# A change to a kernel

A Trainium2 kernel in raw Bass for eight cores. Each change is traced through the code before it is run; then its result is given, and at the end why.

## The inputs

From the reference program:

~~~python
kernel_name = 'mk_decoder_postln_d2_seqx_r8_bf7d46'
~~~

The reference program's inputs, by name, type and shape, before any split over the cores:

~~~text
x: float32 [32, 128, 128]
ctx_1024: float32 [32, 128, 128]
fside_BxSx4_0: float32 [32, 128, 4]
L0_attn_Wq: float32 [128, 128]
L0_attn_bq: float32 [128]
L0_attn_Wk: float32 [32, 128]
L0_attn_bk: float32 [32]
L0_attn_Wv: float32 [32, 128]
L0_attn_bv: float32 [32]
L0_attn_Wo: float32 [128, 128]
L0_attn_bo: float32 [128]
L0_xattn_Wq: float32 [128, 1024]
L0_xattn_Wk: float32 [128, 1024]
L0_xattn_Wv: float32 [128, 1024]
L0_xattn_Wo: float32 [1024, 128]
L0_ffn_switch_w: float32 [128, 8]
L0_ffn_switch_b: float32 [8]
L0_ffn_w1: float32 [8, 128, 512]
L0_ffn_b1: float32 [8, 512]
L0_ffn_w2: float32 [8, 512, 128]
L0_ffn_b2: float32 [8, 128]
L1_attn_w_qkv: float32 [3072, 128]
L1_attn_w_out: float32 [128, 1024]
L1_attn_b_out: float32 [128]
L1_xattn_Wq: float32 [1024, 128]
L1_xattn_bq: float32 [1024]
L1_xattn_Wk: float32 [1024, 128]
L1_xattn_bk: float32 [1024]
L1_xattn_Wv: float32 [1024, 128]
L1_xattn_bv: float32 [1024]
L1_xattn_Wo: float32 [128, 1024]
L1_xattn_bo: float32 [128]
L1_xattn_Wg: float32 [16, 8]
L1_xattn_bg: float32 [16]
L1_ffn_router_w: float32 [128, 8]
L1_ffn_router_b: float32 [8]
L1_ffn_w1: float32 [8, 128, 512]
L1_ffn_b1: float32 [8, 512]
L1_ffn_w2: float32 [8, 512, 128]
L1_ffn_b2: float32 [8, 128]
~~~

## The kernel

This version passes the check below. Parts that the changes do not touch are left out, as marked.

~~~python
from contextlib import ExitStack
import numpy as np
import concourse.bass as bass
from concourse import mybir
# ... lines 5 to 10 stand in the diff
NCORES = 8
NB = 32 // NCORES
S = 128
D = 128
H = 16
G = 4
HG = H // G
E = 8
F = 512
FC = F // 128
HB = 2
HALVES = NB // HB
# ... lines 23 to 25 left out
NEG = -1e30
TWO_PI_HI = 6.28125
# ... lines 28 to 57 stand in the diff
    (("experts1", 3),),
)
class Core:
    def __init__(self, nc, stack, dram):
        self.nc, self.stack, self.dram = nc, stack, dram
        self.sems = {}
        self.freed = {}
        self.started = self.sem("constants_set")
        self.stored = self.sem("outputs_stored")
        self.bank = [stack.enter_context(nc.psum_tensor(f"bank{i}", [128, 512], F32)) for i in range(8)]
        self.x_all = self.sb("x_all", [128, NB * D])
        self.xT_all = self.sb("xT_all", [128, NB * S])
        self.cT_all = self.sb("cT_all", [128, NB * S])
        self.logits_all = self.sb("logits_all", [128, NB * E])
        self.ident = self.sb("ident", [128, 128])
        self.half_power = self.sb("half_power", [128, HB])
        self.eps_tile = self.sb("eps_tile", [128, HB])
        self.zeros = self.sb("zeros", [128, 1])
        self.quarter_turn = self.sb("quarter_turn", [128, 1])
        self.half = self.sb("half", [128, 1])
        self.dve_mark = self.sb("dve_mark", [128, 1])
        self.att_wo = self.sb("att_wo", [128, H * 64 // 128, D])
# ... lines 80 to 96 stand in the diff
        self.s_x = self.sem("x_loaded")
# ... lines 98 to 104 stand in the diff
        return (stack or self.stack).enter_context(self.nc.sbuf_tensor(name, shape, dt))
    def sem(self, name):
        if name not in self.sems:
            self.sems[name] = self.nc.alloc_semaphore(name)
        return self.sems[name]
    def wait_apart(self, v, sem, value):
        v.wait_ge(sem, value)
        v.tensor_copy(self.dve_mark[:, :], self.eps_tile[:, 0:1])
    def take_banks(self, rank, **of):
# ... lines 114 to 132 stand in the diff
def three_products(pe, out, left, right):
    (lh, ll), (rh, rl) = left, right
# ... lines 135 to 137 left out
def claim(engine, before, *banks):
    freed, rank = before
    for bank in banks:
        users = [r for r in range(rank) if bank in freed.get(r, ())]
        if users:
            engine.wait_ge(*freed[users[-1]][bank])
def broadcast_rows(ap, n):
    return bass.AP(tensor=ap.tensor, offset=ap.offset, ap=[[0, n]] + [list(p) for p in ap.ap])
class Geometry:
    NJ = 8
# ... lines 148 to 162 stand in the diff
        used -= BOXES
# ... lines 164 to 171 stand in the diff
        self.s_dist = core.sem("geo_distance_step")
        self.s_floor = core.sem("geo_floor_step")
        self.s_log = core.sem("geo_logs_ready")
        self.s_diff = core.sem("geo_difference_ready")
        self.s_ang = core.sem("geo_angle_step")
        self.s_abs = core.sem("geo_abs_ready")
        self.s_feat = core.sem("geo_features_ready")
        self.s_out = core.sem("geo_stored")
    def load(self, sp):
        sp.dma_start(self.boxes, self.dram["boxes_wide"]).then_inc(self.s_in, 16)
    def store(self, sp):
        for trig, t in enumerate((self.sines, self.cosines)):
            sp.wait_ge(self.s_feat, trig + 1)
            sp.dma_start(self.emb[:, trig, :, :].rearrange("q p w -> p q w"),
                         t.rearrange("p (q w) -> p q w", q=self.PB)).then_inc(self.s_out, 16)
    def pair(self, t, q):
        return t[:, q * self.W:(q + 1) * self.W]
    def by_pairs(self, t, q, r0, r1):
        return self.pair(t, q)[r0:r1].rearrange("p (n m) -> p n m", n=self.NJ)
    def grid(self, t, q, r0, r1):
        return t[r0:r1, q * S:(q + 1) * S].rearrange("p (a n) -> p a n", a=1).broadcast_to([r1 - r0, self.NJ, S])
    def columns(self, t, q, r0, r1):
# ... lines 194 to 200 stand in the diff
            pool.tensor_tensor(self.size, hi, lo, ALU.subtract)
            pool.tensor_tensor(self.size_j, hi_j, lo_j, ALU.subtract).then_inc(self.s_pre, 1)
            pool.wait_ge(self.s_pre, 1)
            pool.tensor_scalar(self.size, self.size, 1.0, 1.0, ALU.mult, ALU.add)
            pool.tensor_scalar(self.size_j, self.size_j, 1.0, 1.0, ALU.mult, ALU.add).then_inc(self.s_pre, 1)
            pool.tensor_tensor(lo[0:K], lo[0:K], hi[0:K], ALU.add)
            pool.tensor_tensor(lo_j[0:K], lo_j[0:K], hi_j[0:K], ALU.add).then_inc(self.s_pre, 1)
# ... lines 208 to 298 stand in the diff
        self.core, self.bank, self.bias, self.router, self.x_ready = core, bank, bias, router, x_ready
        self.b0, self.done = b0, done
        self.steps = 3 + (bias is not None)
        sb = lambda n, shape: core.sb(f"{name}{b0}_{n}", shape, stack=st)
        self.res = sb("res", [128, D])
        self.stats = sb("stats", [128, 6])
        self.mv = sb("mv", [128, 2])
        self.vpe = sb("vpe", [128, 1])
        self.rstd = sb("rstd", [128, 1])
        sem = lambda n: core.sem(f"{name}_{n}")
        self.out_ready = sem("out_ready")
        self.res_step = sem("res_step")
        self.eps_added = sem("eps_added")
        self.rstd_ready = sem("rstd_ready")
        self.xn_ready = sem("xn_ready")
        self.x_turned = sem("x_turned")
        self.x_moved = sem("x_moved")
        if router is not None:
            self.logits_ready = sem("logits_ready")
            self.logits_moved = sem("logits_moved")
    def before(self, b):
# ... lines 320 to 366 left out
class Phase:
    def __init__(self, tensor=None, scalar=None, vector=None, gpsimd=None):
        self.tensor, self.scalar, self.vector, self.gpsimd = tensor, scalar, vector, gpsimd
def rope_phase(core, st, scratch):
    dram = core.dram
    HD, VW = 8, 32
    sb = lambda n, shape: core.sb(f"rope_{n}", shape, stack=st)
    sem = lambda n: core.sem(f"rope_{n}")
    bank_s, bank_p, bank_o, bank_j = core.bank[0:2], core.bank[2], core.bank[3], core.bank[4:6]
    bank_b, bank_t = core.bank[6], core.bank[7]
# ... lines 377 to 379 left out
    shifted = sb("shifted", [128, 2, HG, S])
# ... lines 381 to 385 left out
    first = sb("first", [128, 2 * 192 + 2 * HD])
# ... lines 387 to 389 left out
    wo, bias = out_w[:, 0:D], out_w[:, D:2 * D]
# ... lines 391 to 395 left out
    raw = sb("raw", [128, HG, S])
# ... lines 397 to 399 left out
    s_prj = [sem("projected0"), sem("projected1")]
# ... lines 401 to 406 left out
    s_shift = sem("shifted")
# ... lines 408 to 413 left out
    s_inv = sem("sums_inverted")
# ... lines 415 to 418 left out
    tail = Tail(core, st, "rope", bank_t, bias[:, :], None, lambda b: (core.s_x, 16 * X_LOADS))
    core.take_banks(0, bank0=(s_shift, G * NB), bank1=(s_shift, G * NB), bank2=(s_pT, G * NB), bank3=(s_raw, NB),
                    bank4=(s_mov[0], 2 * NB), bank5=(s_mov[1], NB), bank6=(s_cTm, NB), bank7=(tail.x_moved, NB))
    FIRST_LOADS = 3
    def load(sp):
        sp.dma_start(core.xT_all[:, :], dram["xT"]).then_inc(s_w, 16)
        sp.dma_start(first[:, :], dram["a0_first"]).then_inc(s_w, 16)
        sp.dma_start(core.ident[:, :], dram["identity"]).then_inc(s_w, 16)
# ... lines 427 to 657 left out
        return quarter
# ... lines 659 to 666 stand in the diff
    B0, BEND = NB * layer, NB * (layer + 1)
    HD, CH, FILLS = 64, 8, 3
    SCALE = float(HD) ** -0.5
    sb = lambda n, shape, dt=F32: core.sb(f"cross{layer}_{n}", shape, dt, stack=st)
    sem = lambda n: core.sem(f"cross_{n}")
    bank_s, bank_p, bank_t = core.bank[0:2], core.bank[2], core.bank[6]
    bank_o = core.bank[7 if boxes else 3]
    bank_g = [core.bank[5], core.bank[3]]
    qT = core.qT_mem[:, :, 0:CH * S].rearrange("p a (c n) -> p a c n", c=CH)
    kT = core.kT_mem[:, :, 0:CH * S].rearrange("p a (c n) -> p a c n", c=CH)
# ... lines 677 to 684 stand in the diff
    inv = sb("inv", [128, G, HG])
    rw = sb("router_w", [128, E])
    rb = sb("router_b", [128, E])
    s_w = core.sem(f"cross{layer}_weights_loaded")
    s_prj = [sem("projected0"), sem("projected1")]
# ... lines 690 to 694 left out
    s_inv = sem("sums_inverted")
# ... lines 696 to 701 left out
    bias = None
    if boxes:
        KB = 96
        bias = sb("out_bias", [128, D])
# ... lines 706 to 722 left out
        s_bias = sem("bias_step")
# ... lines 724 to 727 left out
    tail = Tail(core, st, "cross", bank_t, bias[:, :] if boxes else None, (rw[:, :], rb[:, :]), x_before, B0,
                3 * B0)
    before = core.take_banks(
# ... lines 731 to 734 left out
    def bank_j(b, k):
        return core.bank[5 if k == 1 and (not boxes or b == B0) else 4]
    def head(g, i):
        return 8 * (g // 2) + 2 * i + g % 2
    def load(sp):
# ... lines 740 to 757 stand in the diff
            sp.wait_ge(s_box, 2 * (b - 1))
        for trig in range(2):
            for kind in range(2):
                p, r = 64 * trig + 32 * kind, 64 * kind + 32 * par
                sp.dma_start(feats[p:p + 32, par, :, :].rearrange("p a n -> p (a n)"),
                             emb[b // 2, trig, r:r + 32, :]).then_inc(s_feats[par], 16)
    def tensor(pe):
        def fill(k, b, n):
            if boxes and b > B0 and k == 1:
                pe.wait_ge(s_mov[0], FILLS * b + n + 1)
            elif boxes and b > B0 and (b, n) != (B0 + 1, 0):
                pe.wait_ge(s_mov[1], FILLS * b + n)
            elif b > 0 or n > 0:
                pe.wait_ge(s_mov[k], FILLS * b + n)
        def project(b, part, banks):
            if part == 3:
                return
            if part == 0 and 0 in banks:
                pe.wait_ge(*xT_before(b))
            c0 = (b % NB) * S
            for k in banks:
# ... lines 779 to 786 left out
                elif boxes:
# ... lines 788 to 794 stand in the diff
                mm.then_inc(s_prj[k], 1)
        def scores(b, g):
            t, par = G * b + g, b % 2
            for k in range(2):
                pe.wait_ge(s_mov[k], FILLS * (b + 1) - 1)
# ... lines 800 to 834 left out
        def weigh_values(b, half):
# ... lines 836 to 838 left out
            if half == 0:
                for k in range(2):
                    pe.wait_ge(s_mov[k], FILLS * (b + 1))
# ... lines 842 to 847 left out
        def project_out(b):
# ... lines 849 to 854 stand in the diff
        def turn_x(b):
            pe.wait_ge(tail.res_step, tail.before(b) + 1)
# ... lines 857 to 864 stand in the diff
            mm.then_inc(s_bias, 1)
# ... lines 866 to 882 stand in the diff
                project(B0, g, (0, 1))
                return
# ... lines 885 to 891 stand in the diff
                box_weights(b, g - 1)
            if k + 1 < NB and boxes and g > 0:
                project(b + 1, g - 1, (1,))
            if last and g % 2 == 0:
# ... lines 896 to 909 left out
    def vector(v):
# ... lines 911 to 928 left out
        def gate(b, g):
# ... lines 930 to 933 left out
            for X in range(2):
                p = probs[:, g, :, 64 * X:64 * X + 64]
                box = bank_g[X][:, :].rearrange("p (h n) -> p h n", h=8)[:, g % 2:8:2, :]
                ins = v.scalar_tensor_tensor(out=p, in0=box, scalar=CLIP, in1=p, op0=ALU.max, op1=ALU.mult)
# ... lines 938 to 947 left out
        def normalise_probs(b, g):
            t = G * b + g
            if boxes:
                gate(b, g)
                v.wait_ge(s_sum, G * (b - B0) + g + 1)
            else:
                v.wait_ge(s_exp, t + 1)
            v.reciprocal(inv[:, g, :], sums[:, g, :]).then_inc(s_inv, 1)
            v.wait_ge(s_inv, t + 1)
            v.tensor_tensor(probs[:, g, :, :], probs[:, g, :, :], inv[:, g, :].rearrange("p (h a) -> p h a", a=1)
                            .broadcast_to([128, HG, S]), ALU.mult).then_inc(s_norm, 1)
# ... lines 959 to 964 left out
        def split_box_bias():
# ... lines 966 to 979 left out
            for part in range(3):
                r = 32 * part
                v.tensor_copy(bg_wide[r:r + 1, :, :], bg_part[r:r + 1, part, :].rearrange("p (h n) -> p h n", n=1)
                              .broadcast_to([1, H, 64])).then_inc(s_bg, 1)
        def quarter(k, g):
            b = B0 + k
            now, last, older = 0 <= k < NB, 0 <= k - 1 < NB, k >= 2
# ... lines 987 to 990 left out
            if k == -2:
# ... lines 992 to 1000 stand in the diff
                    v.wait_ge(s_w, 16 * len(wl))
                    if boxes:
                        v.wait_ge(s_bq, 1)
# ... lines 1004 to 1009 stand in the diff
            if g == 0 and older:
                tail.residual(v, b - 2)
            if k + 1 < NB and boxes and g > 0:
                empty(b + 1, g - 1)
            if g == 1 and older:
# ... lines 1015 to 1024 stand in the diff
                empty(b + 1, g)
        return quarter
    def scalar(act):
        def empty(b, part, k=0):
            if part == 3:
                return
            par = b % 2
            act.wait_ge(s_prj[k], FILLS * b + part + 1)
# ... lines 1033 to 1042 left out
            for c in range(4):
                ins = act.activation(dst[:, par, 4 * k + c, :], bank_j(b, k)[:, c * S:(c + 1) * S], ACT.Identity,
                                     bias=(bq, bk)[part][:, 4 * k + c:4 * k + c + 1], scale=(SCALE, 1.0)[part])
# ... lines 1046 to 1072 left out
        def quarter(k, g):
            b = B0 + k
            now, last, older = 0 <= k < NB, 0 <= k - 1 < NB, k >= 2
# ... lines 1076 to 1104 left out
    def gpsimd(pool):
        def quarter(k, g):
            if (k, g) == (-3, 3):
                pool.wait_ge(s_ch, 1)
                pool.tensor_tensor(c_parts[1][:, :], core.cT_all[:, :], c_parts[0][:, :].bitcast(F32), ALU.subtract)\
                    .then_inc(s_cl, 1)
            if g == 0 and k >= 2:
                tail.rsqrt(pool, B0 + k - 2)
# ... lines 1113 to 1119 stand in the diff
    GATE_STEPS, GATE_EXP = (9, 18), (2, 8)
    def __init__(self, core):
        self.core = core
        sb, sem = core.sb, lambda n: core.sem("experts_" + n)
# ... lines 1124 to 1126 left out
        self.w2 = sb("experts_w2", [128, E, FC, D])
# ... lines 1128 to 1160 left out
        self.s_bias = sem("bias_added")
# ... lines 1162 to 1167 left out
        for layer in range(2):
# ... lines 1169 to 1183 left out
    def load_w2(self, sp, layer):
        if layer > 0:
            sp.wait_ge(self.s_y, E * HALVES * layer)
        for e in range(E):
            sp.dma_start(self.w2[:, e, :, :],
                         self.core.dram[f"f{layer}_w2"][e].rearrange("(c p) n -> p c n", p=128))\
                .then_inc(self.s_w2, 16)
# ... lines 1191 to 1209 left out
    def layer(self, layer, tail, tail_batches):
        core = self.core
        top2 = layer == 1
        func = ACT.Relu if top2 else ACT.Gelu_apprx_tanh
        bank_h, at_y = core.bank[0:2], (3, 5) if top2 else (7,)
        STEPS = E * HALVES
        before = core.take_banks(2 + 3 * layer, bank0=(self.s_a, FC * STEPS * (layer + 1)),
# ... lines 1217 to 1230 left out
        def tensor(pe):
# ... lines 1232 to 1256 left out
            def quarter(k, g):
                tile, e, i = step_of(k, g)
                first, last = i % STEPS == 0, i % STEPS == STEPS - 1
# ... lines 1260 to 1271 left out
        def scalar(act):
# ... lines 1273 to 1281 left out
            def quarter(k, g):
# ... lines 1283 to 1293 left out
                elif e == E - 1 and i % STEPS < STEPS - 1:
                    high(tile + 1)
                for c in range(FC):
# ... lines 1297 to 1303 stand in the diff
            def low(tile):
                v.wait_ge(self.s_xh, tile + 1)
                v.tensor_tensor(self.xl[:, tile % 2, :], tokens(core.xT_all, tile),
                                self.xh[:, tile % 2, :].bitcast(F32), ALU.subtract).then_inc(self.s_xl, 1)
            def choose(tile, part):
# ... lines 1309 to 1317 left out
                def step(ins):
# ... lines 1319 to 1356 left out
            def add_bias(tile, e):
# ... lines 1358 to 1361 left out
                for t in range(HB):
                    at = self.acc[:, tile % 2, t, :]
                    from_ = tokens(core.x_all, tile)[:, t * D:(t + 1) * D] if e == 0 else at
                    ins = v.scalar_tensor_tensor(out=at, in0=self.b2[:, e * D:(e + 1) * D],
# ... lines 1366 to 1368 left out
            def add_expert(i):
# ... lines 1370 to 1373 left out
                for t in range(HB):
                    at = self.acc[:, tile % 2, t, :]
                    ins = v.scalar_tensor_tensor(out=at, in0=y_half(i)[:, t * D:(t + 1) * D],
# ... lines 1377 to 1394 left out
            def quarter(k, g):
                tile, e, i = step_of(k, g)
                first, last = i % STEPS == 0, i % STEPS == STEPS - 1
# ... lines 1398 to 1436 left out
def levels_phase(core, st, x_before):
    dram = core.dram
    HD, CH = 64, 8
# ... lines 1440 to 1442 left out
    FILLS = 3
    sb = lambda n, shape, dt=F32: core.sb(f"levels_{n}", shape, dt, stack=st)
    sem = lambda n: core.sem(f"levels_{n}")
    bank_s, bank_j, bank_x = core.bank[2:4], core.bank[4:6], core.bank[6]
    bank_o, bank_t = core.bank[0:2], core.bank[7]
# ... lines 1448 to 1458 stand in the diff
    level_scale = sb("level_scale", [128, 1])
# ... lines 1460 to 1471 left out
    s_xe = sem("x_in_moved")
# ... lines 1473 to 1475 left out
    s_prj = [sem("projected0"), sem("projected1")]
# ... lines 1477 to 1479 left out
    s_shift = sem("shifted")
# ... lines 1481 to 1494 left out
    tail = Tail(core, st, "levels", bank_t, bias[:, :], None, x_before)
    SETS = 7
    COARSE_STEPS = 5
    before = core.take_banks(3, bank0=(s_norm, G * NB), bank1=(s_norm, G * NB), bank2=(s_shift, 2 * NB),
                             bank3=(s_shift, 2 * NB), bank4=(s_mov[0], FILLS * NB), bank5=(s_mov[1], FILLS * NB),
                             bank6=(tail.x_moved, NB), bank7=(tail.res_step, tail.before(NB)))
    def heads(g):
        return [8 * (g % 2) + 2 * i + g // 2 for i in range(HG)]
# ... lines 1503 to 1513 stand in the diff
        if f < 4:
            return copy((qT, kT)[f // 2][:, par, h0:h0 + 4, COARSE:WIDE], bank[:, :].rearrange("p (c n) -> p c n", c=4))
        return copy(val[:, par, 2 * h0:2 * h0 + 8, 0:HD], bank[:, :].rearrange("p (h d) -> p h d", d=HD))
    def tensor(pe):
        def turn_in(b):
            pe.wait_ge(*x_before(b))
            if b > 0:
                pe.wait_ge(s_xe, b)
            pe.transpose(bank_x[:, (b % 2) * S:(b % 2 + 1) * S], core.x_all[:, b * D:(b + 1) * D],
                         core.ident[:, :]).then_inc(s_in, 1)
# ... lines 1524 to 1530 stand in the diff
        def pair_and_four(t, a, z):
            return t[:, a:2 * z - a].rearrange("p (a n) -> p a n", a=2)[:, :, 0:16]
        def scores(b, X):
            r, par = 64 * X, b % 2
            for j in range(2):
                pe.wait_ge(s_mov[j], FILLS * b + 2)
# ... lines 1537 to 1555 left out
        def project(b, *fills):
# ... lines 1557 to 1559 left out
            for f in fills:
                k = f % 2
                if b > 0 or f >= 2:
                    pe.wait_ge(s_mov[k], FILLS * b + f // 2)
# ... lines 1564 to 1569 left out
                else:
# ... lines 1571 to 1577 stand in the diff
            pe.wait_ge(s_near, 2 * b + X + 1)
            pe.wait_ge(s_placed, 2 * b + X + 1)
            if g % 2 == 0:
                for j in range(2):
                    pe.wait_ge(s_mov[j], FILLS * (b + 1))
# ... lines 1583 to 1766 left out
    def vector(v):
# ... lines 1768 to 1771 left out
        def shift(b, X):
# ... lines 1773 to 1776 left out
            for level, scale in enumerate((1.0, level_scale[:, 0:1])):
                ins = v.scalar_tensor_tensor(
# ... lines 1779 to 1916 left out
    phase = Phase(tensor, scalar, vector, gpsimd)
    phase.s_xe = s_xe
    phase.projected = [(s, FILLS * NB) for s in s_prj]
    phase.load, phase.load_weights, phase.tail = load, load_weights, tail
    return phase
def decoder_kernel(nc, dram, out, emb):
    with ExitStack() as stack:
        core = Core(nc, stack, dram)
        experts = Experts(core)
        cross0 = cross_phase(core, stack, 0, lambda b: (rope.tail.xn_ready, b + 1),
                             lambda b: (rope.tail.x_moved, b + 1), "f0_router")
        with ExitStack() as st:
# ... lines 1929 to 1949 stand in the diff
                experts.load_w1(sp, 0, 1)
# ... lines 1951 to 1978 stand in the diff
                    sp.dma_start(out[h * HB:(h + 1) * HB, :, :].rearrange("b p n -> p b n"),
# ... lines 1980 to 2027 left out
def host_arrays(x, ctx_1024, fside_BxSx4_0, **w):
# ... lines 2029 to 2051 left out
    qkv = a["L1_attn_w_qkv"]
# ... lines 2053 to 2073 left out
def kernel(**inputs):
# ... lines 2075 to 2078 left out
    for core in range(NCORES):
        mine = {k: np.asarray(v)[core * NB:(core + 1) * NB] if k in BATCHED else v for k, v in inputs.items()}
        per_core.append({"in_" + k: v for k, v in host_arrays(**mine).items()})
    dram = {k[3:]: nc.dram_tensor(k, v.shape, mybir.dt.from_np(v.dtype), kind="ExternalInput").ap()
            for k, v in per_core[0].items()}
    out = nc.dram_tensor("out_x", (NB, S, D), F32, kind="ExternalOutput").ap()
    emb = nc.dram_tensor("box_features", (NB // 2, 2, 128, 8 * S), F32, kind="Internal").ap()
# ... lines 2086 to 2088 left out
~~~

## The check

Each version is built for the chip and then run in the instruction-level simulator with its race detector on. The run must end, and the outputs must be finite and agree with the reference within bounds. A version can fail by a data race, a semaphore race, a deadlock, NaN or inf, wrong values, a read of memory that it has not written, or a refusal by the build. The simulator fills memory that was never written with NaN and refuses most reads of bytes that still belong to an earlier tile. The race detector takes semaphore waits and drains, with what follows from them, as order. Queue order serves between TensorE's matmuls and transposes, except in the row-tile case below; on another engine it does not order a compute instruction's write after an earlier compute instruction's read, whatever the distance. It also counts as data races, when nothing orders them, two engines on one PSUM bank and 32-partition quadrant, reads included; two matmuls from different row tiles of one tiling mode into one bank and quadrant; and two Pool instructions in which different Q7 cores both read or both write the same 16 partitions, the cores being counted from each operand's start partition. A wait on an engine's compute instruction covers its earlier compute instructions. Most reads of SBUF or PSUM bytes last written under another tensor's name are refused, padding included.

## Change 1, to the kernel above

~~~diff
--- before.py
+++ after.py
@@ -5,6 +5,8 @@
 F32 = mybir.dt.float32
 BF16 = mybir.dt.bfloat16
 F32R = mybir.dt.float32r
+I32 = mybir.dt.int32
+NO_SIGN = 0x7FFFFFFF
 ALU = mybir.AluOpType
 ACT = mybir.ActivationFunctionType
 AX = mybir.AxisListType
@@ -28,30 +30,32 @@
 TWO_PI_LO = 2 * np.pi - 6.28125
 MAGIC = 1.5 * 2.0 ** 23
 ANGLE_MAX = 3.1415925
-DISTANCE_AT, FLOOR_AT, LOG_AT = ((0, 1), (0, 3)), ((0, 3), (1, 1)), (3, 1)
-DIFFERENCE_AT, ANGLE_AT = ((3, 2), (3, 3)), (((3, 3), (4, 0)), ((4, 2), (5, 0)))
-BOUND_AT, SINE_AT, COSINE_AT = ((5, 0), (6, 0)), (7, 3), (8, 0)
+PREPARE_AT, INVERT_AT = (4, 1), (5, 3)
+DISTANCE_AT, FLOOR_AT, LOG_AT = ((6, 1), (7, 1)), ((6, 3), (7, 3)), (8, 0)
+DIFFERENCE_AT = ((8, 1), (8, 2))
+ANGLE_AT = (((8, 3), (9, 0), (9, 1)), ((9, 2), (9, 3), (10, 0)))
+BOUND_AT, SINE_AT = ((10, 1), (10, 2)), (11, 3)
 SCHEDULE = (
-    (("rope", -1), ("geometry", -1)),
-    (("rope", 0), ("geometry", 0)),
-    (("rope", 1), ("geometry", 1)),
-    (("rope", 2), ("geometry", 2), ("split0", 0)),
-    (("rope", 3), ("cross0", -1), ("geometry", 3), ("split0", 1)),
-    (("rope", 4), ("cross0", 0), ("geometry", 4), ("split0", 2)),
-    (("rope", 5), ("cross0", 1), ("geometry", 5), ("split0", 3)),
-    (("rope", 6), ("cross0", 2), ("geometry", 6)),
-    (("cross0", 3), ("experts0", -1), ("geometry", 7)),
-    (("cross0", 4), ("geometry", 8), ("experts0", 0)),
-    (("cross0", 5), ("experts0", 1), ("values0", 0)),
-    (("experts0", 2), ("levels", -1), ("cross1", -3)),
-    (("experts0", 3), ("levels", 0)),
-    (("levels", 1), ("cross1", -2), ("split1", 0), ("split1", 1)),
-    (("levels", 2), ("split1", 2)),
+    (("rope", -1),),
+    (("rope", 0),),
+    (("rope", 1),),
+    (("rope", 2),),
+    (("rope", 3), ("cross0", -1)),
+    (("rope", 4), ("cross0", 0), ("geometry", 4), ("split0", 0)),
+    (("rope", 5), ("cross0", 1), ("geometry", 5), ("split0", 1)),
+    (("rope", 6), ("cross0", 2), ("geometry", 6), ("split0", 2)),
+    (("cross0", 3), ("experts0", -1), ("geometry", 7), ("split0", 3)),
+    (("geometry", 8), ("cross0", 4), ("experts0", 0)),
+    (("cross0", 5), ("experts0", 1), ("values0", 0), ("geometry", 9)),
+    (("experts0", 2), ("levels", -1), ("cross1", -3), ("geometry", 10)),
+    (("experts0", 3), ("geometry", 11), ("levels", 0)),
+    (("levels", 1), ("cross1", -2)),
+    (("levels", 2),),
     (("levels", 3), ("values1", 0), ("cross1", -1)),
-    (("cross1", 0), ("levels", 4), ("split1", 3)),
-    (("cross1", 1),),
-    (("cross1", 2),),
-    (("cross1", 3), ("experts1", -1)),
+    (("cross1", 0), ("levels", 4), ("split1", 0)),
+    (("cross1", 1), ("split1", 1)),
+    (("cross1", 2), ("split1", 2)),
+    (("cross1", 3), ("experts1", -1), ("split1", 3)),
     (("cross1", 4), ("experts1", 0)),
     (("cross1", 5), ("experts1", 1)),
     (("experts1", 2),),
@@ -80,17 +84,17 @@
         self.att_w = [self.sb(f"att_w{n}", [128, H * 64]) for n in "qk"]
         with ExitStack() as first:
             self.att_w.append(self.sb("att_wv", [128, H * 64], stack=first))
-            self.lev_mem = self.sb("lev_mem", [128, 4 * H * 64], stack=first)
+            self.late_mem = self.sb("late_mem", [128, 4 * H * 64], stack=first)
+        self.wv_low = [self.sb("wv_low0", [128, H * 64], F32R)]
+        self.sb("late_wqk_place", [128, 2 * H * 64])
+        self.wv_low.append(self.sb("wv_low1", [128, H * 64], F32R))
+        self.sb("late_wo_place", [128, H * 64])
         self.wv_high = self.sb("wv_high", [128, H * 64], F32R)
-        self.sb("lev_wqk_place", [128, 2 * H * 64])
-        self.wv_low = self.sb("wv_low", [128, H * 64], F32R)
-        self.sb("lev_wo_place", [128, H * 64])
-        self.lev_w = [self.lev_mem[:, i * H * 64:(i + 1) * H * 64] for i in range(3)]
-        self.lev_wo = self.lev_mem[:, 3 * H * 64:4 * H * 64].rearrange("p (c n) -> p c n", n=D)
+        self.late_w = [self.late_mem[:, i * H * 64:(i + 1) * H * 64] for i in range(3)]
+        self.late_wo = self.late_mem[:, 3 * H * 64:4 * H * 64].rearrange("p (c n) -> p c n", n=D)
         self.qT_mem = self.sb("qT_mem", [128, 2, 8 * 192])
         self.kT_mem = self.sb("kT_mem", [128, 2, 8 * 224])
         self.val_mem = self.sb("val_mem", [128, 2, H * 68])
-        self.shifted_mem = self.sb("shifted_mem", [128, 2, HG * S])
         self.probs_mem = self.sb("probs_mem", [128, G, HG * S])
         self.ctx_mem = self.sb("ctx_mem", [128, 2, H, 64])
         self.ctxT_mem = self.sb("ctxT_mem", [128, 8, S])
@@ -98,7 +102,8 @@
         self.s_ctx = self.sem("context_loaded")
         self.att_loaded = self.sem("att_weights_loaded")
         self.lev_loaded = self.sem("lev_weights_loaded")
-        self.s_wv = self.sem("wv_loaded")
+        self.late_loaded = self.sem("late_weights_loaded")
+        self.s_wv = [self.sem("wv_loaded0"), self.sem("wv_loaded1")]
         self.s_wvh = self.sem("wv_high_ready")
         self.s_wvl = self.sem("wv_low_ready")
     def sb(self, name, shape, dt=F32, stack=None):
@@ -114,19 +119,20 @@
         self.freed[rank] = {int(name[4:]): told for name, told in of.items()}
         return self.freed, rank
 def value_weights(core, layer, old_read=()):
+    raw = (core.att_w[2][:, :], core.late_w[2])[layer]
     def scalar(act):
         def quarter(k, g):
             if g == 2 * (1 - layer):
-                act.wait_ge(core.s_wv, 16 * (layer + 1))
+                act.wait_ge(core.s_wv[layer], 16)
                 for read in old_read:
                     act.wait_ge(*read)
-                act.activation(core.wv_high[:, :], core.lev_w[2], ACT.Copy).then_inc(core.s_wvh, 1)
+                act.activation(core.wv_high[:, :], raw, ACT.Copy).then_inc(core.s_wvh, 1)
         return quarter
     def gpsimd(pool):
         def quarter(k, g):
             if g == 2 * (1 - layer):
                 pool.wait_ge(core.s_wvh, layer + 1)
-                pool.tensor_tensor(core.wv_low[:, :], core.lev_w[2], core.wv_high[:, :].bitcast(F32), ALU.subtract)\
+                pool.tensor_tensor(core.wv_low[layer][:, :], raw, core.wv_high[:, :].bitcast(F32), ALU.subtract)\
                     .then_inc(core.s_wvl, 1)
         return quarter
     return Phase(scalar=scalar, gpsimd=gpsimd)
@@ -148,15 +154,15 @@
     PB = NB // 2
     K = 64
     W = NJ * S
-    ANGLE_STEPS = 7 * PB
-    def __init__(self, core, emb, scratch):
+    ANGLE_STEPS = 5 * PB
+    def __init__(self, core, emb):
         NJ, PB, W = self.NJ, self.PB, self.W
         self.core, self.dram, self.emb = core, core.dram, emb
         used = 0
         def part(n):
             nonlocal used
             used += n
-            return core.lev_mem[:, used - n:used]
+            return core.late_mem[:, used - n:used]
         self.pos = part(PB * W)
         BOXES = 2 * PB * (S + NJ)
         self.boxes = part(BOXES)
@@ -164,8 +170,8 @@
         self.lo, self.hi, self.lo_j, self.hi_j = part(PB * S), part(PB * S), part(PB * NJ), part(PB * NJ)
         self.size, self.size_j = part(PB * S), part(PB * NJ)
         self.quarter_turn = core.quarter_turn
-        self.sines, self.cosines = self.pos, core.lev_mem[:, PB * W:2 * PB * W]
-        self.turns, self.off = scratch[:, 0:PB * W], scratch[:, PB * W:2 * PB * W]
+        self.sines, self.cosines = self.pos, core.late_mem[:, PB * W:2 * PB * W]
+        self.turns = self.cosines[:, (PB - 1) * W:PB * W]
         self.s_in = core.sem("geo_boxes_loaded")
         self.s_pre = core.sem("geo_prepared")
         self.s_inv = core.sem("geo_sizes_inverted")
@@ -194,7 +200,7 @@
         return t[r0:r1, q * self.NJ:(q + 1) * self.NJ].rearrange("p (n a) -> p n a", a=1)\
             .broadcast_to([r1 - r0, self.NJ, S])
     def gpsimd(self, pool):
-        K, pos = self.K, self.pos
+        K = self.K
         def prepare():
             lo, hi, lo_j, hi_j = self.lo, self.hi, self.lo_j, self.hi_j
             pool.wait_ge(self.s_in, 16)
@@ -208,91 +214,91 @@
             pool.wait_ge(self.s_pre, 3)
             pool.tensor_scalar(lo[0:K], lo[0:K], 0.5, 0.0, ALU.mult, ALU.add)
             pool.tensor_scalar(lo_j[0:K], lo_j[0:K], 0.5, 0.0, ALU.mult, ALU.add).then_inc(self.s_pre, 1)
-        def distance(q):
-            t = self.by_pairs(pos, q, 0, K)
-            pool.wait_ge(self.s_pre, 4)
-            pool.tensor_tensor(t, self.grid(self.lo, q, 0, K), self.columns(self.lo_j, q, 0, K), ALU.subtract)\
-                .then_inc(self.s_dist, 1)
-            pool.wait_ge(self.s_inv, 1)
-            pool.wait_ge(self.s_dist, 2 * q + 1)
-            pool.tensor_tensor(t, t, self.grid(self.size, q, 0, K), ALU.mult).then_inc(self.s_dist, 1)
-        def angle(q, part):
-            t, m, off, n = self.pair(pos, q), self.pair(self.turns, q), self.pair(self.off, q), 7 * q
-            if part == 0:
-                pool.wait_ge(self.s_log, 2)
-                pool.wait_ge(self.s_diff, q + 1)
-                pool.tensor_scalar(t, t, 100.0, 0.0, ALU.mult, ALU.add).then_inc(self.s_ang, 1)
-                pool.wait_ge(self.s_ang, n + 1)
-                pool.tensor_scalar(m, t, float(1 / (2 * np.pi)), MAGIC, ALU.mult, ALU.add).then_inc(self.s_ang, 1)
-                pool.wait_ge(self.s_ang, n + 2)
-                pool.tensor_scalar(m, m, 1.0, -MAGIC, ALU.mult, ALU.add).then_inc(self.s_ang, 1)
-            else:
-                for step, turn in enumerate((TWO_PI_HI, TWO_PI_LO)):
-                    pool.wait_ge(self.s_ang, n + 3 + 2 * step)
-                    pool.tensor_scalar(off, m, -turn, 0.0, ALU.mult, ALU.add).then_inc(self.s_ang, 1)
-                    pool.wait_ge(self.s_ang, n + 4 + 2 * step)
-                    pool.tensor_tensor(t, t, off, ALU.add).then_inc(self.s_ang, 1)
         def quarter(k, g):
-            if (k, g) == (-1, 0):
+            if (k, g) == PREPARE_AT:
                 prepare()
-            for q in range(self.PB):
-                if (k, g) == DISTANCE_AT[q]:
-                    distance(q)
-                for part in range(2):
-                    if (k, g) == ANGLE_AT[q][part]:
-                        angle(q, part)
         return quarter
     def vector(self, v):
         K, pos = self.K, self.pos
+        def distance(q):
+            t = self.by_pairs(pos, q, 0, K)
+            v.wait_ge(self.s_pre, 4)
+            v.tensor_tensor(t, self.grid(self.lo, q, 0, K), self.columns(self.lo_j, q, 0, K), ALU.subtract)\
+                .then_inc(self.s_dist, 1)
+            v.wait_ge(self.s_inv, 1)
+            v.wait_ge(self.s_dist, 2 * q + 1)
+            v.tensor_tensor(t, t, self.grid(self.size, q, 0, K), ALU.mult).then_inc(self.s_dist, 1)
         def floor(q):
             t = self.pair(pos, q)[0:K]
             v.wait_ge(self.s_dist, 2 * q + 2)
-            v.scalar_tensor_tensor(out=t, in0=t, scalar=-1.0, in1=t, op0=ALU.mult, op1=ALU.max)\
-                .then_inc(self.s_floor, 1)
+            v.tensor_scalar(t.bitcast(I32), t.bitcast(I32), NO_SIGN, None, ALU.bitwise_and).then_inc(self.s_floor, 1)
             v.wait_ge(self.s_floor, 2 * q + 1)
             v.tensor_scalar(t, t, 0.001, None, ALU.max).then_inc(self.s_floor, 1)
         def difference(q):
             v.wait_ge(self.s_log, 1)
             v.tensor_tensor(self.by_pairs(pos, q, K, 128), self.grid(self.lo, q, K, 128),
                             self.columns(self.lo_j, q, K, 128), ALU.subtract).then_inc(self.s_diff, 1)
+        def angle(q, part):
+            t, m, n = self.pair(pos, q), self.turns, 5 * q
+            if part == 0:
+                v.wait_ge(self.s_log, 2)
+                v.wait_ge(self.s_diff, q + 1)
+                v.tensor_scalar(t, t, 100.0, None, ALU.mult).then_inc(self.s_ang, 1)
+                v.wait_ge(self.s_ang, n + 1)
+                v.tensor_scalar(m, t, float(1 / (2 * np.pi)), MAGIC, ALU.mult, ALU.add).then_inc(self.s_ang, 1)
+            elif part == 1:
+                v.wait_ge(self.s_ang, n + 2)
+                v.tensor_scalar(m, m, MAGIC, None, ALU.subtract).then_inc(self.s_ang, 1)
+                v.wait_ge(self.s_ang, n + 3)
+                v.scalar_tensor_tensor(out=t, in0=m, scalar=-TWO_PI_HI, in1=t, op0=ALU.mult, op1=ALU.add)\
+                    .then_inc(self.s_ang, 1)
+            else:
+                v.wait_ge(self.s_ang, n + 4)
+                v.scalar_tensor_tensor(out=t, in0=m, scalar=-TWO_PI_LO, in1=t, op0=ALU.mult, op1=ALU.add)\
+                    .then_inc(self.s_ang, 1)
         def bound(q):
             t = self.pair(pos, q)
-            v.wait_ge(self.s_ang, self.ANGLE_STEPS // self.PB * (q + 1))
+            v.wait_ge(self.s_ang, self.ANGLE_STEPS)
             v.tensor_scalar(t, t, ANGLE_MAX, -ANGLE_MAX, ALU.min, ALU.max).then_inc(self.s_abs, 1)
             v.wait_ge(self.s_abs, 2 * q + 1)
-            v.scalar_tensor_tensor(out=self.pair(self.cosines, q), in0=t, scalar=-1.0, in1=t, op0=ALU.mult,
-                                   op1=ALU.max).then_inc(self.s_abs, 1)
+            v.tensor_scalar(self.pair(self.cosines, q).bitcast(I32), t.bitcast(I32), NO_SIGN, None, ALU.bitwise_and)\
+                .then_inc(self.s_abs, 1)
         def quarter(k, g):
-            if (k, g) == (-1, 3):
+            if (k, g) == INVERT_AT:
                 v.wait_ge(self.s_pre, 2)
                 v.reciprocal(self.size[0:K], self.size[0:K]).then_inc(self.s_inv, 1)
             for q in range(self.PB):
-                if (k, g) == FLOOR_AT[q]:
+                if (k, g) == DISTANCE_AT[q]:
+                    distance(q)
+                elif (k, g) == FLOOR_AT[q]:
                     floor(q)
                 elif (k, g) == DIFFERENCE_AT[q]:
                     difference(q)
+                elif (k, g) in ANGLE_AT[q]:
+                    angle(q, ANGLE_AT[q].index((k, g)))
                 elif (k, g) == BOUND_AT[q]:
                     bound(q)
         return quarter
     def scalar(self, act):
         K = self.K
         def logs():
+            act.preload_act_table(ACT.Ln)
             act.wait_ge(self.s_pre, 2)
             act.activation(self.lo[K:128], self.size[K:128], ACT.Ln)
             act.activation(self.lo_j[K:128], self.size_j[K:128], ACT.Ln).then_inc(self.s_log, 1)
             act.wait_ge(self.s_floor, 2 * self.PB)
             act.activation(self.pos[0:K], self.pos[0:K], ACT.Ln).then_inc(self.s_log, 1)
-            act.preload_act_table(ACT.Exp)
+            act.preload_act_table(ACT.Gelu_apprx_tanh)
         def quarter(k, g):
             if (k, g) == LOG_AT:
                 logs()
             elif (k, g) == SINE_AT:
+                act.preload_act_table(ACT.Sin)
                 act.wait_ge(self.s_abs, 2 * self.PB)
                 act.activation(self.sines, self.pos, ACT.Sin).then_inc(self.s_feat, 1)
-            elif (k, g) == COSINE_AT:
                 act.activation(self.cosines, self.cosines, ACT.Sin, bias=self.quarter_turn[:, :], scale=-1.0)\
                     .then_inc(self.s_feat, 1)
-                act.preload_act_table(ACT.Gelu_apprx_tanh)
+                act.preload_act_table(ACT.Exp)
         return quarter
 class Tail:
     def __init__(self, core, st, name, bank, bias=None, router=None, x_ready=None, b0=0, done=0):
@@ -659,8 +665,7 @@
     phase = Phase(tensor, scalar, vector, gpsimd)
     phase.load, phase.load_rest, phase.tail = load, load_rest, tail
     return phase
-def cross_phase(core, st, layer, x_before, xT_before, router, emb=None, scratch=None,
-                fold_after=None, rest_free=None):
+def cross_phase(core, st, layer, x_before, xT_before, router, emb=None, scratch=None, rest_free=None):
     dram = core.dram
     boxes = layer == 1
     w = "x1" if boxes else "x0"
@@ -677,8 +682,9 @@
     val = core.val_mem[:, :, 0:H * HD].rearrange("p a (h d) -> p a h d", h=H)
     probs = core.probs_mem[:, :, :].rearrange("p g (h n) -> p g h n", h=HG)
     ctxT = core.ctxT_mem
-    wq, wk, wv = core.att_w
-    wo = core.att_wo
+    wq, wk, wv = core.late_w if boxes else [t[:, :] for t in core.att_w]
+    wo = core.late_wo if boxes else core.att_wo[:, :, :]
+    w_loaded = (core.late_loaded, 48) if boxes else (core.att_loaded, 64)
     probsT = core.ctx_mem[:, :, :, :].rearrange("p a h d -> p (a h d)").rearrange("p (h n) -> p h n", h=H)
     top = sb("top", [128, 2, HG])
     sums = sb("sums", [128, G, HG])
@@ -740,18 +746,11 @@
         for t, source in wl:
             sp.dma_start(t, source).then_inc(s_w, 16)
     def load_weights(sp):
-        if layer > 0:
-            for k in range(2):
-                sp.wait_ge(s_prj[k], FILLS * B0)
-            sp.wait_ge(tail.out_ready, B0)
-        for t, n in zip(core.att_w, "qk" if boxes else "qkv"):
-            sp.dma_start(t[:, :], dram[f"{w}_w{n}"]).then_inc(core.att_loaded, 16)
-        sp.dma_start(core.att_wo[:, :, :], dram[w + "_wo"].rearrange("(c p) n -> p c n", p=128))\
-            .then_inc(core.att_loaded, 16)
-    def load_value_weights(sp, old_read):
-        for read in old_read:
-            sp.wait_ge(*read)
-        sp.dma_start(core.lev_w[2], dram[w + "_wv"]).then_inc(core.s_wv, 16)
+        if boxes:
+            sp.dma_start(wv, dram[w + "_wv"]).then_inc(core.s_wv[1], 16)
+        for t, n in zip((wq, wk) if boxes else (wq, wk, wv), "qkv"):
+            sp.dma_start(t, dram[f"{w}_w{n}"]).then_inc(w_loaded[0], 16)
+        sp.dma_start(wo, dram[w + "_wo"].rearrange("(c p) n -> p c n", p=128)).then_inc(w_loaded[0], 16)
     def load_feats(sp, b):
         par = b % 2
         if b >= 2:
@@ -788,7 +787,7 @@
                     pe.wait_ge(s_cl, 1)
                     pe.wait_ge(core.s_wvl, 2)
                     mm = three_products(pe, bank_j(b, k)[:, :], [t[:, c0:c0 + S] for t in c_parts],
-                                        [t[:, k * 512:(k + 1) * 512] for t in (core.wv_high, core.wv_low)])
+                                        [t[:, k * 512:(k + 1) * 512] for t in (core.wv_high, core.wv_low[1])])
                 else:
                     mm = pe.matmul(bank_j(b, k)[:, :], core.cT_all[:, c0:c0 + S], wv[:, k * 512:(k + 1) * 512],
                                    start=True, stop=True)
@@ -849,6 +848,8 @@
             pe.wait_ge(s_cTm, 2 * (b + 1))
             if b > B0:
                 tail.bank_free(pe, b - 1)
+            elif boxes:
+                pe.wait_ge(s_bias, 3)
             for c in range(CH):
                 mm = pe.matmul(bank_t[:, 0:D], ctxT[:, c, :], wo[:, c, :], start=(c == 0), stop=(c == CH - 1))
             mm.then_inc(tail.out_ready, 1)
@@ -857,8 +858,6 @@
             tail.turn_x(pe, b, bank_t[:, 0:S])
         def fold_value_bias():
             pe.wait_ge(s_bias, 1)
-            pe.wait_ge(core.att_loaded, 112)
-            pe.wait_ge(*fold_after)
             for c in range(CH):
                 mm = pe.matmul(bank_t[:, 3 * D:4 * D], bv_wide[:, c, :], wo[:, c, :], start=(c == 0),
                                stop=(c == CH - 1))
@@ -866,17 +865,13 @@
         def quarter(k, g):
             b = B0 + k
             now, last, older = 0 <= k < NB, 0 <= k - 1 < NB, k >= 2
-            if k == -3:
-                return
-            if k == -2:
-                if g == 2:
-                    fold_value_bias()
+            if k <= -2:
                 return
             if k == -1:
                 if g == 0:
                     pe.wait_ge(s_w, 16 * len(wl))
                     pe.wait_ge(core.s_ctx, 16)
-                    pe.wait_ge(core.att_loaded, 112 if boxes else 64)
+                    pe.wait_ge(*w_loaded)
                     if boxes:
                         pe.wait_ge(s_bg, 10)
                     claim(pe, before, 4, 5)
@@ -885,7 +880,9 @@
             if k == 0:
                 claim(pe, before, *((0, 1), (5, 3) if boxes else (), (2,), ())[g])
             if k == 1:
-                claim(pe, before, *((7 if boxes else 3,), (), (), (6,))[g])
+                claim(pe, before, *((7 if boxes else 3,), (6,), (), ())[g])
+                if boxes and g == 1:
+                    fold_value_bias()
             if now and g % 2 == 0:
                 scores(b, g)
             if now and boxes and g % 2 == 1:
@@ -992,9 +989,6 @@
                 if g == 1:
                     v.tensor_copy(bv_wide[:, :, :], bv[:, :].rearrange("p (c a) -> p c a", a=1)
                                   .broadcast_to([128, CH, 128])).then_inc(s_bias, 1)
-                elif g == 3:
-                    v.wait_ge(s_bias, 2)
-                    v.tensor_tensor(bias[:, :], bias[:, :], bank_t[:, 3 * D:4 * D], ALU.add).then_inc(s_bias, 1)
                 return
             if k == -1:
                 if g == 0:
@@ -1004,6 +998,13 @@
                 if not boxes:
                     empty(B0, g)
                 return
+            def normalise_previous():
+                if now and g > 0:
+                    normalise_probs(b, g - 1)
+                elif last and g == 0:
+                    normalise_probs(b - 1, 3)
+            if not boxes:
+                normalise_previous()
             if now and g % 2 == 0:
                 largest(b, g)
                 largest(b, g + 1)
@@ -1015,10 +1016,11 @@
                 tail.normalise(v, b - 2)
             if g == 2 and older:
                 tail.move_logits(v, b - 2)
-            if now and g > 0:
-                normalise_probs(b, g - 1)
-            elif last and g == 0:
-                normalise_probs(b - 1, 3)
+            if boxes:
+                normalise_previous()
+            if boxes and (k, g) == (1, 2):
+                v.wait_ge(s_bias, 2)
+                v.tensor_tensor(bias[:, :], bias[:, :], bank_t[:, 3 * D:4 * D], ALU.add).then_inc(s_bias, 1)
             if last and not boxes and g % 2 == 0:
                 move_context(b - 1, g // 2)
             if k + 1 < NB and not boxes:
@@ -1113,7 +1115,6 @@
         return quarter
     phase = Phase(tensor, scalar, vector, gpsimd)
     phase.load, phase.load_weights, phase.load_feats, phase.tail = load, load_weights, load_feats, tail
-    phase.load_value_weights = load_value_weights
     phase.projected = [(s, FILLS * BEND) for s in s_prj]
     return phase
 class Experts:
@@ -1297,7 +1298,7 @@
                     act.wait_ge(self.s_h, 2 * i + c // 2 + 1)
                     act.activation(self.hid[:, i % 2, c, :], hidden_chunk(c), func,
                                    bias=self.b1[:, layer, e, c:c + 1]).then_inc(self.s_a, 1)
-                if e == E - 1 and not top2:
+                if e == E - 1 and i % STEPS < STEPS - 1 and not top2:
                     act.preload_act_table(ACT.Exp)
             return quarter
         def vector(v):
@@ -1448,11 +1449,11 @@
     qT = core.qT_mem[:, :, 0:CH * WIDE].rearrange("p a (c n) -> p a c n", c=CH)
     kT = core.kT_mem[:, :, 0:CH * WIDE].rearrange("p a (c n) -> p a c n", c=CH)
     val = core.val_mem[:, :, :].rearrange("p a (h d) -> p a h d", h=H)
-    shifted = core.shifted_mem[:, :, :].rearrange("p a (h n) -> p a h n", h=16)
+    shifted = core.probs_mem[:, 2:4, :].rearrange("p a (h n) -> p a h n", h=16)
     probs = core.probs_mem[:, 0:2, :].rearrange("p a (h n) -> p a h n", h=16)
     ctx, ctxT = core.ctx_mem, core.ctxT_mem
-    wq, wk = core.lev_w[0:2]
-    wo = core.lev_wo
+    wq, wk = core.att_w[0:2]
+    wo = core.att_wo
     bias = sb("bias", [128, D])
     mask = sb("mask", [128, 2, 32])
     quad = sb("quad", [128, 4])
@@ -1503,11 +1504,14 @@
     def load(sp):
         for t, source in wl:
             sp.dma_start(t, source).then_inc(s_w, 16)
-    def load_weights(sp):
-        sp.dma_start(core.lev_w[2], dram["a1_wv"]).then_inc(core.s_wv, 16)
-        for t, n in zip(core.lev_w, "qk"):
-            sp.dma_start(t, dram[f"a1_w{n}"]).then_inc(core.lev_loaded, 16)
-        sp.dma_start(wo, dram["a1_wo"].rearrange("(c p) n -> p c n", p=128)).then_inc(core.lev_loaded, 16)
+    def load_weights(sp, projected, projected_out):
+        for read in projected:
+            sp.wait_ge(*read)
+        sp.dma_start(core.att_w[2][:, :], dram["a1_wv"]).then_inc(core.s_wv[0], 16)
+        for t, n in zip(core.att_w, "qk"):
+            sp.dma_start(t[:, :], dram[f"a1_w{n}"]).then_inc(core.lev_loaded, 16)
+        sp.wait_ge(*projected_out)
+        sp.dma_start(wo[:, :, :], dram["a1_wo"].rearrange("(c p) n -> p c n", p=128)).then_inc(core.lev_loaded, 16)
     def bank_to_store(copy, par, f):
         bank = bank_j[f % 2]
         h0 = 4 * (f % 2)
@@ -1524,7 +1528,6 @@
         def turn_x(b):
             if b == 0:
                 pe.wait_ge(s_xe, NB)
-                pe.wait_ge(core.sem("cross_bias_step"), 3)
             else:
                 pe.wait_ge(tail.x_moved, b)
             tail.turn_x(pe, b, bank_x[:, 2 * S:3 * S])
@@ -1571,7 +1574,7 @@
                     pe.wait_ge(s_xl, b + 1)
                     pe.wait_ge(core.s_wvl, 1)
                     mm = three_products(pe, bank_j[k][:, :], [t[:, :] for t in x_parts],
-                                        [t[:, k * 512:(k + 1) * 512] for t in (core.wv_high, core.wv_low)])
+                                        [t[:, k * 512:(k + 1) * 512] for t in (core.wv_high, core.wv_low[0])])
                 mm.then_inc(s_prj[k], 1)
         def weigh_values(b, g):
             X = g // 2
@@ -1929,21 +1932,20 @@
             rope = rope_phase(core, st, experts.hid[:, :, :, :].rearrange("p a c n -> p (a c n)"))
         experts0 = experts.layer(0, cross0.tail, 0)
         levels = levels_phase(core, stack, lambda b: (experts.s_xn, b // HB + 1))
-        geometry = Geometry(core, emb, experts.w2[:, :, :, :].rearrange("p e c n -> p (e c n)"))
+        geometry = Geometry(core, emb)
         cross1 = cross_phase(core, stack, 1, lambda b: (levels.tail.xn_ready, b - NB + 1),
                              lambda b: (levels.tail.x_moved, b - NB + 1), "f1_router", emb,
                              experts.hid[:, 0, :, :].rearrange("p c n -> p (c n)"),
-                             (levels.s_xe, NB), (rope.tail.x_moved, NB))
+                             (rope.tail.x_moved, NB))
         experts1 = experts.layer(1, cross1.tail, NB)
         phases = dict(rope=rope, cross0=cross0, experts0=experts0, levels=levels, cross1=cross1, experts1=experts1,
                       split0=experts.split(0), split1=experts.split(1),
-                      values0=value_weights(core, 0, cross0.projected), values1=value_weights(core, 1),
+                      values0=value_weights(core, 0), values1=value_weights(core, 1, levels.projected),
                       geometry=Phase(scalar=geometry.scalar, vector=geometry.vector, gpsimd=geometry.gpsimd))
         with nc.Block() as block:
             @block.sync
             def _(sp):
                 rope.load(sp)
-                geometry.load(sp)
                 rope.load_rest(sp)
                 sp.dma_start(core.cT_all[:, :], dram["ctxT"]).then_inc(core.s_ctx, 16)
                 experts.load_w1(sp, 0, 0)
@@ -1951,28 +1953,27 @@
                 cross0.load(sp)
                 cross0.load_weights(sp)
                 experts.load_small(sp)
+                geometry.load(sp)
                 experts.load_b2(sp, 0)
+                experts.load_w2(sp, 0)
                 experts.load_w1(sp, 0, 2)
                 experts.load_w1(sp, 0, 3)
-                sp.wait_ge(geometry.s_ang, geometry.ANGLE_STEPS)
-                experts.load_w2(sp, 0)
+                sp.wait_ge(rope.tail.x_moved, NB)
+                levels.load(sp)
+                cross1.load(sp)
+                levels.load_weights(sp, cross0.projected, (cross0.tail.out_ready, NB))
                 experts.load_w1(sp, 1, 0)
                 experts.load_w1(sp, 1, 1)
                 geometry.store(sp)
                 sp.wait_ge(geometry.s_out, 32)
-                levels.load_weights(sp)
-                sp.wait_ge(rope.tail.x_moved, NB)
-                levels.load(sp)
-                cross1.load(sp)
+                cross1.load_weights(sp)
                 cross1.load_feats(sp, 0)
                 cross1.load_feats(sp, 1)
-                cross1.load_weights(sp)
                 experts.load_w2(sp, 1)
                 experts.load_b2(sp, 1)
                 experts.load_w1(sp, 1, 2)
+                cross1.load_feats(sp, 2)
                 experts.load_w1(sp, 1, 3)
-                cross1.load_value_weights(sp, levels.projected)
-                cross1.load_feats(sp, 2)
                 cross1.load_feats(sp, 3)
                 for h in range(HALVES):
                     sp.wait_ge(experts.s_xn, HALVES + h + 1)
~~~

### Trace

1. Hunks.
- I32 and NO_SIGN added; geometry times and SCHEDULE rewritten.
- Core: `late_mem` replaces `lev_mem`; `wv_low0` and `wv_low1` added; `wv_high` is separate; `shifted_mem` is gone; `late_loaded` and a split `s_wv` added.
- value_weights: raw source chosen per layer.
- Geometry: distances and angles move from Pool to Vector, `turns` lies inside `cosines`, abs becomes bitwise_and, both sines sit at (11, 3).
- cross: cross1 uses `late_w` and `late_wo`, fold_value_bias moves to k=1, the bank 6 claim moves to g=1, cross0's normalise comes earlier.
- levels: weights in `att_w`/`att_wo`, `shifted` in `probs_mem[:, 2:4]`.
- Experts: one preload condition. SP: load order.

2. Overlay, in floats per partition: `att_wv` 0..1024, `late_mem` 1024..5120. After the inner stack closes: `wv_low0` 0..1024, `late_wqk_place` 1024..3072, `wv_low1` 3072..4096, `late_wo_place` 4096..5120. So `wv_low0` covers `att_wv`, and `wv_low1` covers `late_w[2]`, which is late_mem 2048..3072. Each subtraction is elementwise in place: raw is read under its DMA-written name and low is written under its own. Later reads in three_products use `core.wv_low[0]` or `[1]`. No read under a foreign name is seen. `wv_high` now costs 4 KiB and `shifted_mem` gave back 2*4*128*4 = 4 KiB, so space is unchanged.

3. Value weights, layer 0. SP waits on `cross0.projected`, then loads `att_wv` and increments s_wv[0] by 16. Scalar waits 16, writes wv_high, s_wvh=1; Pool waits 1 and writes low0, s_wvl=1. Cross0's matmul reads of att_wv are covered by the projected counts. Layer 1: Scalar waits s_wv[1] at 16 and `levels.projected`, so wv_high is not overwritten under levels' matmuls; s_wvh=2, s_wvl=2, and cross1 waits 2. Closed.

4. Weight counts. cross0: q, k, v, wo on att_loaded = 64. cross1: q, k, wo on late_loaded = 48, wv on s_wv[1]. levels: q, k, wo on lev_loaded = 48, as before. `att_wo` is overwritten only after `(cross0.tail.out_ready, NB)`, 4 increments from project_out. Closed.

5. Geometry layout, W=1024: pos 0..2048, boxes/lo/hi/lo_j/hi_j 2048..2592 (544 = 256+256+16+16), size 2592..2848, size_j ..2864. Cosines are 2048..4096 and turns 3072..4096. Does turns strike lo or size while live? 3072 > 2864, so no. bound(0) does write over lo and size; it waits s_ang >= 10, which follows both differences (s_diff 2) and s_log 2, so Scalar's reads of size are also done. bound(1) writes over turns; the last reader is step 10. Closed.

6. Angle counts. q=0: t*100 gives 1; m waits 1, gives 2; subtract waits 2, gives 3; fused steps give 4 and 5. q=1, n=5: t*100 gives 6, and the overwrite of m waits 6, covering the read of m at 5. The last gives 10 = ANGLE_STEPS. Each Vector RAW has a wait. Angle(1) part 2 is at (10,0), bound at (10,1), in queue order. Distance incs are 1,2 and 3,4; floor(0) waits 2 and floor(1) waits 4; s_floor ends at 4 = 2*PB, which Scalar waits for at (8,0), after (7,3). Difference at (8,1) waits s_log 1 from (8,0). Nothing cyclic.

7. Is bitwise_and on int32 legal? Input and output are both 4-byte bitcasts in SBUF. The Trainium skill's page on DVE scalar operands and raw-bit mode says AND is exact on the lane and an immediate is a raw 32-bit pattern. Clearing bit 31 gives |t|. Two-input operations start both inputs at partition 0, or both at 64, so no quadrant hazard arises.

8. Late memory handover. Store waits s_feat 1 and 2, and SP waits s_out 32 before `cross1.load_weights`. Both stores have landed; Vector, Scalar and Pool reads precede s_feat through s_pre, s_log and s_abs. The write of q/k/wv/wo is ordered.

9. `shifted` in probs_mem slots 2..3. Does levels overwrite slots still read by cross0? Levels' scores use bank 2, and rank claiming takes cross0's final bank-2 use before shift can see scores. Does cross1's exp overwrite shifted before levels is done? Its scores claim banks 0 and 1 at k=0 g=0, waiting levels' s_norm at G*NB, the last context normalisation, downstream of every levels exp. Levels' own probs are slots 0..1, disjoint. Closed as far as printed.

10. Value bias fold. bv_wide is written at k=-2 (s_bias 1). At k=1 g=1 TensorE claims bank 6 (levels x_moved 4, from the previous row) and folds, s_bias 2. At k=1 g=2 Vector waits 2, adds, s_bias 3. project_out(B0) waits 3 before writing bank 6, so no collision; residual waits out_ready and thus sees bias. The buffer behind bv_wide is in left-out lines; if it is the hid scratch, experts0 has finished and experts1 step 0 comes later.

11. The claim at k=1 g=1 also applies to cross0. There it waits rope's s_cTm at 4 in the row of rope 5, two quarters earlier than before. If TensorE turned rope's last context in rope 5 g=2, this would stick. Bank 3 is already claimed at g=0 of that row on s_raw 4, so the raw context is moved by then, and rope precedes cross0 in each quarter. The rope quarter itself is left out; this stays unproved, with no printed line showing a cycle.

12. cross0's normalise before largest. At g=2, normalise(b,1) waits exp(1), whose largest ran at g=0. At g=0, normalise(b-1,3) waits on largest from g=2 of the previous row. None needs this quarter's Vector work in the printed code.

13. SP order. rope x_moved, cross0 projected and out_ready precede w1(1,*); these come from rows through cross0 4, and levels -1 starts two rows later. geometry.store waits the row of geometry 11, and cross1 -1 is three rows on. load_feats(2) waits s_box 2 from batch 0, and sits before w1(1,3), so cross1 2 can be fed. split1 0..3 now match rows cross1 0..3. The waits inside load_w1 are left out; no inversion is printed. Levels' removed wait on bias step 3 goes with the moved fold.

14. Weighing: the riskiest new access is Vector's use of turns inside cosines, closed by `v.wait_ge(self.s_ang, self.ANGLE_STEPS)`. The residual doubt is the earlier bank 6 claim in cross0, which would deadlock. No certain fault stands, so a pass is forecast.

Verdict before the run: it passes the check (chance of passing: 75 in 100).

### Result

The version passed the check. It also gave the right result on a Trainium2 chip.

## Why change 1 passed

A near version failed with a data race:

~~~text
PsumBankConflict: PSUM bank conflict (core 0): PE WRITE(bank6) and the earlier DVE READ(bank6) both use PSUM bank 6, partitions 0-31, and nothing orders them: the earlier instruction is DVE instruction #545 and engine PE is only synchronized with DVE instructions through #544.
Prior Instruction I-5163 : DVE TensorTensor wait:S[cross_bias_step]>=2 out=[dt.float32@cross1_out_bias_set:[[128, 128], [1, 128]]] in=[dt.float32@cross1_out_bias_set:[[128, 128], [1, 128]], dt.float32@bank6_set+384:[[512, 128], [1, 128]]] op=AluOpType.add  update:S[cross_bias_step]++1
[cut]
~~~

From that version to this one:

~~~diff
--- before.py
+++ after.py
@@ -849,4 +849,6 @@
             if b > B0:
                 tail.bank_free(pe, b - 1)
+            elif boxes:
+                pe.wait_ge(s_bias, 3)
             for c in range(CH):
                 mm = pe.matmul(bank_t[:, 0:D], ctxT[:, c, :], wo[:, c, :], start=(c == 0), stop=(c == CH - 1))
@@ -1017,11 +1019,11 @@
             if boxes:
                 normalise_previous()
+            if boxes and (k, g) == (1, 2):
+                v.wait_ge(s_bias, 2)
+                v.tensor_tensor(bias[:, :], bias[:, :], bank_t[:, 3 * D:4 * D], ALU.add).then_inc(s_bias, 1)
             if last and not boxes and g % 2 == 0:
                 move_context(b - 1, g // 2)
             if k + 1 < NB and not boxes:
                 empty(b + 1, g)
-            if boxes and (k, g) == (1, 2):
-                v.wait_ge(s_bias, 2)
-                v.tensor_tensor(bias[:, :], bias[:, :], bank_t[:, 3 * D:4 * D], ALU.add).then_inc(s_bias, 1)
         return quarter
     def scalar(act):
~~~

The easiest place to break is bank 6 in cross1's second batch slot. TensorE folds the value bias into `bank_t[:, 3 * D:4 * D]`, Vector adds that slice to `bias`, and `project_out(B0)` then writes `bank_t[:, 0:D]`. The columns are disjoint, but the bank and quadrants are the same. For b > B0 `tail.bank_free(pe, b - 1)` stands before the write; for B0 it is skipped.

The passing version adds `elif boxes: pe.wait_ge(s_bias, 3)`. The third increment is the add's own `.then_inc(s_bias, 1)`, so the wait covers the read.

The near version lacks that wait. Its message names the pair's reader, the TensorTensor with `cross_bias_step>=2` reading `bank6_set+384` (3 * 128), DVE #545, while PE knows DVE only through #544. The writer is only "PE WRITE(bank6)", likely the first matmul of `project_out(B0)`. The moved add does not cure it: between its old and new places stand only `not boxes` calls, so cross1's instruction order is unchanged.

The deciding rule is in the message and in the Trainium skill's page "PSUM — Partial Sum Buffer": two engines on one bank and quadrant need an order, whatever the columns. The near version was not run on a chip; by that page an actual overlap there raises `PSUM_COLLISION`.

The trace in hindsight. The forecast was right. Step 10 decided it: "project_out(B0) waits 3 before writing bank 6, so no collision" is the line whose absence broke the near version. The final step ranked `turns` inside `cosines` as the riskiest access; its count of 10 = 5 * 2 holds, but the near run points at bank 6. Steps 9, 10, 11 and 13 rested partly on left-out lines: levels' `s_norm` chain, the memory behind bv_wide, rope's quarter, and the waits in `load_w1`. The pass settles step 11's doubt: the claim of bank 6 on `(s_cTm, NB)` = 4, now at g=1, does not deadlock, and no SP wait inverts the order in step 13.

To carry over. When a one-off PSUM result moves into a bank that a running phase writes, check that the first writer after it is ordered after the reader, for example by a wait on the reader's own increment or on a later compute instruction of its engine, including the first batch that skips the usual bank-free wait, even where the columns are disjoint.
